# A change to a kernel

A Trainium2 kernel in raw Bass. Each change is traced through the code before it is run; then its result is given, and at the end why.

## The kernel

This version passes the check below. Parts that the changes do not touch are left out, as marked.

~~~python
from contextlib import ExitStack
import concourse.bass as bass
from concourse import mybir
F32 = mybir.dt.float32
F32R = mybir.dt.float32r
F16 = mybir.dt.float16
I32 = mybir.dt.int32
U32 = mybir.dt.uint32
U16 = mybir.dt.uint16
ALU = mybir.AluOpType
ACT = mybir.ActivationFunctionType
AX = mybir.AxisListType
N, D, TT, PT = 625, 1024, 5, 125
NP, NH = 628, 314
# ... lines 15 to 31 left out
    def at(self, *key):
        return (None, 0) if self.counting else self.value[key]
# ... lines 34 to 36 left out
        self.count, self.passed, self.regs, self.parts = {}, {}, {}, 0
    def wait_ge(self, *reached):
        for sem, value in reached:
            if value and self.passed.get(sem.name, 0) < value:
                self.e.wait_ge(sem, value)
                self.passed[sem.name] = value
# ... lines 43 to 45 left out
        for key in keys:
            self.points.put(key, sem, value)
        return sem, n
    def mark(self, *key):
        return self.step(self.sem, 1, [key] if key else [])
# ... lines 51 to 54 left out
    def before(self, sem):
        return sem, self.count.get(sem.name, 0)
# ... lines 57 to 66 left out
def program(nc, ctx, A, out):
    points = Points()
    at = points.at
# ... lines 70 to 78 left out
    P1 = R0 + 40960
# ... lines 80 to 86 left out
    def place(name, shape, dt, offset):
        assert offset + size_of(shape, dt) <= TOP, (name, offset + size_of(shape, dt) - TOP)
        return nc.alloc_sbuf_tensor_at(name, shape, dt, offset=offset)
# ... lines 90 to 96 left out
    def bank(i, n=1):
        return PS[:, i * 512:(i + n) * 512]
    def scratch(name, shape, dt=F32):
        return nc.dram_tensor(name, shape, dt, kind="Internal").ap()
    def cols(t):
# ... lines 102 to 109 stand in the diff
    activations = sem("activations")
# ... lines 111 to 118 left out
    bdmask = const("bdmask", [128, 130], F32)
# ... lines 120 to 133 left out
    def declare(ap, parts=4):
# ... lines 135 to 158 left out
    Wgnn, Wk1 = [], []
# ... lines 160 to 164 left out
    Ws3, We1, We2, We3 = [], [], [], []
# ... lines 166 to 188 left out
        first, ring = [r for r in RINGS if r[0] <= i][-1]
# ... lines 190 to 210 left out
    def move_rows(x, out, in_, sem, *key):
        x.e.dma_start(out[0:112], in_[0:112]).then_inc(*x.step(sem, 16, []))
        x.e.dma_start(out[112:PT], in_[112:PT]).then_inc(*x.lands(sem, *key))
# ... lines 214 to 233 left out
                v.e.tensor_tensor(LOW[p][:, 0:w], RAW[p][:, 0:w], high_of(i)[:, 0:w], ALU.subtract).then_inc(*v.step(signal, 1, [("low", i)]))
    def rows(p, dst, xh, xl, xs, part, kts, first, last):
        wh, wl = high_of(part), LOW[PLACE_OF[part]]
        p.wait_ge(at("high", part), at("low", part))
        for j, kt in enumerate(kts):
            c = slice(512 * j, 512 * j + 512)
            p.e.matmul(dst, xh[:, kt, xs], wh[:, c], start=first and j == 0, stop=False)
            p.e.matmul(dst, xh[:, kt, xs], wl[:, c], start=False, stop=False)
            ins = p.e.matmul(dst, xl[:, kt, xs], wh[:, c], start=False, stop=last and j == len(kts) - 1)
# ... lines 243 to 249 stand in the diff
            if keys:
                ins.then_inc(*p.marks(*keys))
    def turn_tile(p, b, x, *key):
        ps = bank(b, 2).rearrange("p (k c) -> p k c", k=8)[:, :, 0:PT]
        for k in range(8):
            ins = p.e.transpose(ps[:, k, :], x[:, k * 128:(k + 1) * 128], ident[0:PT, 0:PT])
        ins.then_inc(*p.mark(*key))
    def high_tile(a, b, hi, *key):
        ps = bank(b, 2).rearrange("p (k c) -> p k c", k=8)[:, :, 0:PT]
        a.e.activation(hi, ps, ACT.Copy).then_inc(*a.mark(*key))
    def low_tile(v, b, hi, lo, *key):
        ps = bank(b, 2).rearrange("p (k c) -> p k c", k=8)[:, :, 0:PT]
# ... lines 262 to 264 left out
        e.tensor_scalar(w.bitcast(I32), x.bitcast(I32), 1, None, op0=ALU.arith_shift_right).then_inc(*v.mark())
# ... lines 266 to 296 left out
    XTH = place("xt_high", [128, 8, 640], F32R, R0)
    XTL = place("xt_low", [128, 8, 640], F32R, R0 + 20480)
# ... lines 299 to 309 left out
    TMP = [place(f"tmp{i}", [PT, 512], F32, P1 + 70688 + 2048 * i) for i in range(2)]
# ... lines 311 to 327 left out
    lohr = place("e_lohr", [1, 4, NB], F32, P1 + 67456)
    bnd = place("e_bnd", [1, 4 * NB], I32, P1 + 74784)
    many = const("many", [1, 2], F32)
    manyi = const("many_int", [1, 1], I32)
    mt = const("sel_tmp", [128, 24], F32)
    dis = const("rsqrt_degree", [PT, TT], F32)
    deg = const("degree", [PT, TT], F32)
# ... lines 335 to 343 stand in the diff
    xsem = [sem(f"x_sem{t}") for t in range(TT)]
# ... lines 345 to 370 left out
    def fill_half_tensor(p, n, half):
        of, w, h, t = FILL[n]
        b = 4 + n % 2
        if half == 0:
            p.wait_ge(at("xl", "x", t), at("pads"))
            if n > 1:
                p.wait_ge(at("fill out", n - 2))
            elif n == 0:
# ... lines 379 to 385 stand in the diff
    def fill_out_vector(v, n):
# ... lines 387 to 394 left out
    def fill_out_scalar(a, n):
        of, w, h, t = FILL[n]
        i, sl = n % 2, slice(512 * h, 512 * h + 512)
        tmp = TMP[i][:, :]
# ... lines 399 to 407 left out
        a.e.activation(tmp, dst, ACT.Relu, scale=-1.0).then_inc(*a.mark())
        a.wait_ge(a.last)
        a.e.activation(tmp, tmp, ACT.Exp, scale=-1.0).then_inc(*a.mark())
        a.e.activation(dst, dst, ACT.Relu).then_inc(*a.mark(*key))
    def fill_out_gpsimd(g, n):
# ... lines 413 to 421 left out
        if of == "root":
            sl, tmp = slice(512 * h, 512 * h + 512), TMP[n % 2][:, :]
# ... lines 424 to 432 left out
    def start_tensor(p):
# ... lines 434 to 443 left out
        p.wait_ge(at("pads"))
        for j, part in enumerate(Wk[0]):
            if j == 3:
# ... lines 447 to 453 stand in the diff
        fill(2)
# ... lines 455 to 511 left out
            high_tile(a, TURN_BANK[t], XTH[:, :, seat(t)], "xh", "x", t)
# ... lines 513 to 578 left out
            low_tile(v, TURN_BANK[t], XTH[:, :, seat(t)], XTL[:, :, seat(t)], "xl", "x", t)
# ... lines 580 to 712 left out
        e.scalar_tensor_tensor(sel(1), sel(3), float(N), sel(1), op0=ALU.mult, op1=ALU.add).then_inc(*v.mark())
# ... lines 714 to 716 left out
        e.tensor_copy(tokm[:, :], sel(4)).then_inc(*v.mark("tokens"))
# ... lines 718 to 725 left out
    def start_gpsimd(g):
# ... lines 727 to 749 left out
        e.iota(tidi[:, :], [[128, 2]], base=0, channel_multiplier=1).then_inc(*g.mark("tid iota"))
        g.wait_ge(g.last)
        e.iota(bsti[:, :], [[128, NB]], base=0, channel_multiplier=0).then_inc(*g.mark())
# ... lines 753 to 756 left out
            e.memset(looks[:, i, 0:1], float(least)).then_inc(*g.mark(*("looks",) if i else ()))
# ... lines 758 to 767 stand in the diff
        e = g.e
# ... lines 769 to 771 left out
        e.iota(eqi[:, :], [[1, 128]], base=0, channel_multiplier=-1).then_inc(*g.mark("order iota"))
# ... lines 773 to 787 left out
    def edges_sync(s):
        for b in range(NB):
# ... lines 790 to 792 left out
            if b % 4 == 3:
                stg = STG[c % 2]
                s.wait_ge(at("copied", b), s.before(asem[c % 2]), s.before(csem[c % 2]))
                s.e.dma_start(cntd[:, 64 * c:64 * c + 64].unsqueeze(0), stg[0:1, 0, :, :]).then_inc(*s.lands(csem[c % 2], "counts stored", c))
                move_rows(s, adj.rearrange("p m r d -> p (m r) d")[:, :, 64 * c:64 * c + 64], stg[1:PT + 1, :, :, :].rearrange("p m r d -> p (m r) d"), asem[c % 2], "adj stored", c)
# ... lines 798 to 801 left out
        pass
# ... lines 803 to 825 stand in the diff
        g.e.dma_start(m.BQ[:, :], A[f"{m.p}_bq"]).then_inc(*g.lands(m.bq_sem, "bias q", m.p))
    def mixer_tensor(p, m, x_ok, banks_ok, kv_ready, head_rows):
        e = p.e
        p.wait_ge(*x_ok)
        for q in range(8):
            h, mb = divmod(q, 4)
            b = 2 * (q % 2)
            p.wait_ge(*[at("q min", m.p, q - 2)] if q > 1 else banks_ok)
            for part in m.wq[h]:
                p.wait_ge(at("high", part), at("low", part))
                wh, wl = high_of(part), LOW[PLACE_OF[part]]
                for j in range(2):
                    kt = 2 * (part % 4) + j
# ... lines 839 to 845 stand in the diff
                    ins.then_inc(*p.marks(*keys))
        kvp = bank(4, 4).rearrange("p (a c) -> p a c", a=8)
        p.wait_ge(*kv_ready)
# ... lines 849 to 875 stand in the diff
                head_rows(p, h, t)
    def mixer_scalar(a, m, before, out_rows, beside=lambda q: None):
        e = a.e
# ... lines 879 to 890 stand in the diff
        high_parts(a, ahead(a, m.wo[0][0], 0))
        for t in range(TT):
            a.wait_ge(at("turned", m.p, t))
            high_tile(a, AO_BANK[t], m.OH[:, :, seat(t)], "xh", m.p, t)
# ... lines 895 to 898 left out
    def mixer_vector(v, m, before, denominator, out_rows):
        e = v.e
# ... lines 901 to 920 stand in the diff
        for t in range(TT):
            for g in range(2):
                ps = bank(2 * g, 2).rearrange("p (a c) -> p a c", a=4)
                n = m.nrm[g][:, :].rearrange("p (a c) -> p a c", a=4)
                v.wait_ge(at("heads", m.p, t, g))
# ... lines 926 to 929 left out
                e.tensor_tensor(m.AO[t % 2][:, 512 * g:512 * g + 512].rearrange("p (a c d) -> p a c d", a=4, c=2),
                                ps[0:PT, :, 0:128].rearrange("p a (c d) -> p a c d", c=2),
                                n.unsqueeze(3).to_broadcast([PT, 4, 2, 64]), ALU.mult).then_inc(*v.mark("heads out", m.p, t, g))
# ... lines 933 to 935 left out
        for h in range(2):
            for t in range(TT):
                low_parts(v, ahead(v, m.wo[h][0], t, m.more[h] if t == TT - 1 else 1))
# ... lines 939 to 945 stand in the diff
    lnx = const("x_twice", [PT, 2, TT], F32)
    def counted():
        return [at("adj stored", 8), at("adj stored", 9), at("counts stored", 8), at("counts stored", 9), at("own column"), at("root stored", 28), at("root stored", 29), at("k", 9)]
    def mix0_tensor(p):
        mixer_tensor(p, M0, [at("xl", "x", 4), at("pads")], [at("copied", 39)],
                     [at("k", 9), at("fill out", 19), at("ones v"), at("fill out", 28), at("fill out", 29)], lambda p, h, t: None)
        p.wait_ge(at("own column"), at("xl", "L0_mix", 4))
        p.e.transpose(bank(5)[:, 0:128], eqm[:, :], ident[:, :]).then_inc(*p.mark("column turned"))
    def mix0_scalar(a):
        def beside(q):
# ... lines 956 to 960 left out
    def mix0_vector(v):
        e = v.e
        def out_rows(v, h, t):
            sl, n = slice(512 * h, 512 * h + 512), TT * h + t
            v.wait_ge(at("o", "L0_mix", n), at("x base", n))
            e.tensor_tensor(XB[:, t, sl], XB[:, t, sl], bank(n % 4)[0:PT, :], ALU.add).then_inc(*v.mark("o out", "L0_mix", n))
        e.tensor_scalar(lnx[:, 0, :], rstd[:, :], 1.0, None, op0=ALU.add).then_inc(*v.mark())
        e.scalar_tensor_tensor(lnx[:, 1, :], lnmv[:, :, 0], -1.0, rstd[:, :], op0=ALU.mult, op1=ALU.mult).then_inc(*v.mark("x twice"))
        mixer_vector(v, M0, counted(), ALU.max, out_rows)
        v.wait_ge(at("column turned"))
        e.scalar_tensor_tensor(eqm[:, :], bank(5)[:, 0:128], sel(6), lower[:, :], op0=ALU.is_equal, op1=ALU.mult).then_inc(*v.mark())
        v.wait_ge(v.last)
        e.tensor_reduce(sel(7), eqm[:, :], axis=AX.X, op=ALU.max).then_inc(*v.mark())
        v.wait_ge(v.last)
# ... lines 975 to 980 stand in the diff
                g.e.tensor_tensor(x, x, BO[:, :], ALU.add).then_inc(*g.mark("x base", TT * h + t))
    def mix0_sync(s):
        s.wait_ge(*counted())
        for t in range(TT):
            move_rows(s, XB[:, t, :], A["x"][t * PT:(t + 1) * PT, :], xbs[t], "x again", t)
# ... lines 986 to 1089 left out
        ps = bank(6, 2).rearrange("p (m c) -> p m c", c=128)[0:PT, 0:TT, 0:PT]
# ... lines 1091 to 1095 left out
        ps = bank(6, 2).rearrange("p (m c) -> p m c", c=128)[0:PT, 0:TT, 0:PT]
# ... lines 1097 to 1142 left out
    UTH = place("ut_high", [128, 8, 640], F32R, G0)
    UTL = place("ut_low", [128, 8, 640], F32R, G0 + 20480)
    XG = [place(f"x_tile{i}", [PT, D], F32, SPARE + 4096 * i) for i in range(2)]
    BG = place("bias_g", [PT, D], F32, SPARE + 12288)
# ... lines 1147 to 1150 left out
    bg_sem = sem("bg_sem")
# ... lines 1152 to 1158 stand in the diff
            rows_tile(p, t, parts, XTH, XTL, t, "z begun", h, t, last=False)
# ... lines 1160 to 1177 left out
        high_tile(a, 6, UTH[:, :, seat(t)], "xh", "u", t)
# ... lines 1179 to 1196 left out
        low_tile(v, 6, UTH[:, :, seat(t)], UTL[:, :, seat(t)], "xl", "u", t)
        v.wait_ge(at("x tile", t))
        normalize(v, t, XG[t % 2][:, :], XG[t % 2][:, :], rstd, "xg", t)
    def gated_vector(v, h, t):
        n = TT * h + t
        i, sl = n % 4, slice(512 * h, 512 * h + 512)
# ... lines 1203 to 1226 left out
    def load_acc(g, n):
        h, t = divmod(n, TT)
        g.wait_ge(at("x1", n - 4) if n > 3 else at("u", 79), g.before(aps[n % 4]))
        g.e.dma_start(AP_[n % 4][:, :], acc[t * PT:(t + 1) * PT, 512 * h:512 * h + 512]).then_inc(*g.lands(aps[n % 4], "acc in", n))
# ... lines 1231 to 1236 stand in the diff
        for n in range(4, 10):
# ... lines 1238 to 1255 left out
    x1s = [sem(f"x1_sem{t}") for t in range(TT)]
# ... lines 1257 to 1281 left out
    def node_logits(p, f, t, dst, xh, xl, xs, *key, beside=None):
        w = dst.shape[-1]
        kts = 1024 // w
        parts = Wnode[f]
        for j, part in enumerate(parts):
            wh, wl = high_of(part), LOW[PLACE_OF[part]]
            p.wait_ge(at("high", part), at("low", part))
            last = j == len(parts) - 1
            for k in range(kts):
                c = slice(w * k, w * k + w)
                for n, (x, y) in enumerate(((xh, wh), (xh, wl), (xl, wh))):
                    ins = p.e.matmul(dst, x[:, kts * j + k, xs], y[:, c], start=j == 0 and k == 0 and n == 0, stop=last and k == kts - 1 and n == 2)
            keys = ([("used", part)] if t == TT - 1 else []) + ([key] if last else [])
            if keys:
                ins.then_inc(*p.marks(*keys))
            if beside and j == beside[0]:
                beside[1]()
# ... lines 1299 to 1327 left out
        e, ps = p.e, bank(b)
# ... lines 1329 to 1337 left out
        e, ps, m = v.e, bank(b), TT * n
# ... lines 1339 to 1348 left out
        ps = bank(b)
# ... lines 1350 to 1354 left out
    def route_rows_vector(v, name, fs, b):
        v.wait_ge(at("tokens", name))
        for i, f in enumerate(fs):
            o, tmp = bank(b)[:, 192 + 32 * i:216 + 32 * i], stmp[:, 8 * i:8 * i + 8]
# ... lines 1359 to 1362 left out
            v.e.tensor_tensor(OUTI[f][:, :], tmp, o[:, 0:8], ALU.add).then_inc(*v.mark("rows", f))
# ... lines 1364 to 1384 left out
    def nodes_tensor(p):
        def turn(t, bank_ok):
            p.wait_ge(at("xn1", t), bank_ok)
# ... lines 1388 to 1397 stand in the diff
            for k in range(8):
# ... lines 1399 to 1416 left out
        decide_qv(3, beside=(0, lambda: route_tokens_tensor(p, "k", 1, 4)))
        decide_qv(4, beside=(2, first_rows))
# ... lines 1419 to 1421 left out
            high_tile(a, 6 - 2 * (t % 2), XTH[:, :, seat(t)], "xh", "xn1", t)
# ... lines 1423 to 1438 left out
            low_tile(v, 6 - 2 * (t % 2), XTH[:, :, seat(t)], XTL[:, :, seat(t)], "xl", "xn1", t)
# ... lines 1440 to 1558 left out
        def __init__(self, first, end, table, gelu, picked=(), kept=None):
# ... lines 1560 to 1576 left out
        raw, parts = ((BR1, B1), (BR2, B2))[layer]
# ... lines 1578 to 1580 left out
        raw, high, low = bias_slices(layer, n)
# ... lines 1582 to 1586 left out
        raw, high, low = bias_slices(layer, n)
# ... lines 1588 to 1596 left out
    def leaves_tensor(p, run, free, within, between):
# ... lines 1598 to 1612 left out
        def first(n):
            xh, xl = rows_of_group(n)
# ... lines 1615 to 1690 left out
        def parts(n, layer, ps):
            for k, part in enumerate(ps):
                high_parts(a, min(part + 5, run.split_end))
                if n % 2 == 0 and k == bias_turn(n, layer):
                    bias_high(a, run, layer, n)
        opening(a, turn_rows)
        if run.first not in run.picked:
# ... lines 1698 to 1739 left out
        v.e.tensor_scalar(LM[n % 2][:, :].rearrange("p (a l) -> p a l", a=2), some, LF[f][:, g:g + 1], None, op0=ALU.is_equal).then_inc(*v.mark("mask", n))
# ... lines 1741 to 1745 left out
        v.e.tensor_tensor(XGL[0][:, ks, :], picked_rows(half), XGH[0][:, ks, :], ALU.subtract).then_inc(*v.marks(("picked low", half), *[("xl", "g", 24)] if half else []))
    def leaf_rows_low(v, n):
        ps = bank(rows_bank(n), 2).rearrange("p (k c) -> p k c", k=8)
        v.wait_ge(at("xh", "g", n))
        xh, xl = rows_of_group(n)
        v.e.tensor_tensor(xl[:, :, :], ps, xh[:, :, :], ALU.subtract).then_inc(*v.mark("xl", "g", n))
    def leaves_vector(v, run, before, within, between):
        e = v.e
        def parts(n, layer, ps):
            for k, part in enumerate(ps):
                low_parts(v, min(part + 5, run.split_end))
                if n % 2 == 0 and k == bias_turn(n, layer):
                    bias_low(v, run, layer, n)
# ... lines 1759 to 1839 left out
        ps = bank(3)
# ... lines 1841 to 1864 left out
        ps = bank(3)
# ... lines 1866 to 1878 left out
        ps = bank(3)
# ... lines 1880 to 1942 left out
        first = "kqvf".index(fs[0])
# ... lines 1944 to 1972 left out
    ETH = [place(f"et_high{i}", [PT, TT, 126], F32R, R0 + 49152 + 5056 * i) for i in range(2)]
    ETL = [place(f"et_low{i}", [PT, TT, 126], F32R, R0 + 49152 + 5056 * i + 2528) for i in range(2)]
# ... lines 1975 to 1998 left out
        first = "kqvf".index(f) * 8
# ... lines 2000 to 2040 left out
                route_ranks_tensor(p, "qv", 2, 2, at("right k", 4))
            if u == 4:
                route_tokens_tensor(p, "qv", 2, 2)
# ... lines 2044 to 2051 left out
        ps = bank(b, 2)[0:PT, :].rearrange("p (k c) -> p k c", c=128)[:, 0:TT, 0:PT]
# ... lines 2053 to 2059 left out
    def attend_tensor(p, t, ks):
        xh, xl, b = ETH[t % 2], ETL[t % 2], attention_bank(t)
# ... lines 2062 to 2084 left out
        for half in halves:
# ... lines 2086 to 2142 left out
        high_tile(a, q_bank(t), QTH[:, :, 0:PT], "xh", "q", t)
# ... lines 2144 to 2176 left out
                high_tile(a, 0, KTH[:, :, cols(t)], "xh", "k", t)
# ... lines 2178 to 2198 left out
            high_tile(a, 0, YTH[t % 2][:, :, 0:PT], "xh", "y", t)
# ... lines 2200 to 2219 left out
        ps = bank(2, 2)[0:PT, :].rearrange("p (a c) -> p a c", a=2)[:, :, 0:NH]
# ... lines 2221 to 2224 left out
        v.e.tensor_reduce(m, ps, axis=AX.XY, op=ALU.max).then_inc(*v.mark())
# ... lines 2226 to 2229 left out
        low_tile(v, q_bank(t), QTH[:, :, 0:PT], QTL[:, :, 0:PT], "xl", "q", t)
# ... lines 2231 to 2258 left out
                low_tile(v, 0, KTH[:, :, cols(t)], KTL[:, :, cols(t)], "xl", "k", t)
# ... lines 2260 to 2277 left out
            low_tile(v, 0, YTH[t % 2][:, :, 0:PT], YTL[t % 2][:, :, 0:PT], "xl", "y", t)
# ... lines 2279 to 2373 left out
    def attention_sync(s):
        scored = at("score", 4)
# ... lines 2376 to 2449 left out
    M1 = mixer_buffers("L1_mix", P1 + 20480, Wq1, Wo1, (4, 4))
    def gnn_bank(n):
        return 6 + n % 2 if n < TT else n % 4
    def f_stored():
        return [at("y stored", 29), at("y stored", 30), at("rows cleared")]
    def x2_free():
        return [at("x2 normal", 4), at("xl", "x2", 4)] + [at("x2 stored", t) for t in range(TT)]
    def graph_tensor(p):
# ... lines 2458 to 2461 left out
        def gnn(h, t):
# ... lines 2463 to 2466 left out
            rows_tile(p, t, Wgnn[h], XTH, XTL, gnn_bank(n), "gnn", n)
        def base():
# ... lines 2469 to 2471 left out
        def merge(t):
            b = MERGED[t]
            p.wait_ge(at("y out", 31), at("row of slot"), at("x2", t - 2) if t > 1 else at("right f", 4))
            for h in range(2):
                ins = p.e.matmul(bank(b + h)[0:PT, :], PUT[:, cols(t)], YKEPT[:, 512 * h:512 * h + 512], start=t > 0, stop=True)
# ... lines 2477 to 2485 stand in the diff
            for t in ts:
                n = TT * h + t
                p.wait_ge(at("k1 out", n - 4) if n > 3 else at("gnn out", 4) if n == 2 else at("gnn out", 3) if n == 3 else at("xl", "x2", 4))
                rows_tile(p, t, Wk1[h], XTH, XTL, 4 + t % 4, "k1", n)
# ... lines 2490 to 2526 left out
    def graph_scalar(a):
# ... lines 2528 to 2533 left out
            high_tile(a, 4, XTH[:, :, seat(t)], "xh", "x2", t)
        def gnn(h, t):
# ... lines 2536 to 2573 left out
    def graph_vector(v):
# ... lines 2575 to 2582 left out
            low_tile(v, 4, XTH[:, :, seat(t)], XTL[:, :, seat(t)], "xl", "x2", t)
        def gnn(h, t):
# ... lines 2585 to 2600 left out
        def keys(h, ts=range(TT)):
            for t in ts:
                n, sl = TT * h + t, slice(512 * h, 512 * h + 512)
# ... lines 2604 to 2616 left out
            e.tensor_tensor(X2[:, t, :], X2[:, t, :] if t else XQ[0][:, :], bank(MERGED[t], 2)[0:PT, :], ALU.add).then_inc(*v.mark("x2", t))
# ... lines 2618 to 2644 left out
    def graph_gpsimd(g):
        e = g.e
        def keys(h):
            for t in range(TT):
# ... lines 2649 to 2651 left out
                e.tensor_tensor(dst, dst, TMP[t % 2][:, :], ALU.add).then_inc(*g.mark("k1 rows", n))
        def store(h):
# ... lines 2654 to 2667 stand in the diff
        bias_rows(g, GB[:, :], A["L1_gnn_b"][512:1024], "bias gnn", 1)
# ... lines 2669 to 2671 left out
        g.wait_ge(at("sum", 1, 4))
# ... lines 2673 to 2692 left out
    x3s = [sem(f"x3_sem{t}") for t in range(TT)]
# ... lines 2694 to 2700 left out
        high_tile(a, 4 + 2 * (t % 2), XTH[:, :, seat(t)], "xh", "x4", t)
    def low_fourth(v, t):
        v.wait_ge(at("xh", "x4", t))
        low_tile(v, 4 + 2 * (t % 2), XTH[:, :, seat(t)], XTL[:, :, seat(t)], "xl", "x4", t)
# ... lines 2705 to 2711 left out
        mixer_tensor(p, M1, [at("xl", "x2", 4), at("pads 2")], [at("v1 out", 9)],
                     [at("k1 rows", 9), at("v1 out", 9), at("ones v1"), at("k1 out", 9)], head_rows)
# ... lines 2714 to 2729 left out
    def mix1_vector(v):
# ... lines 2731 to 2736 left out
        def out_rows(v, h, t):
            n, sl = TT * h + t, slice(512 * h, 512 * h + 512)
# ... lines 2739 to 2741 left out
            v.wait_ge(at("o", "L1_mix", n), at("x3 base", t))
            e.tensor_tensor(X3[:, t, sl], X3[:, t, sl], bank(n % 4)[0:PT, :], ALU.add).then_inc(*v.mark("o out", "L1_mix", n))
# ... lines 2744 to 2746 left out
                fourth(max(t - 1, 0), t + 1)
# ... lines 2748 to 2753 stand in the diff
    def mix1_sync(s):
        s.wait_ge(at("heads out", "L1_mix", 4, 1), *[at("acc1 stored", h, j) for h in range(2) for j in range(TT)])
        for t in range(TT):
            move_rows(s, X3[:, t, :], acc1[t * PT:(t + 1) * PT, :], x3s[t], "x3 in", t)
# ... lines 2758 to 2771 left out
    SHTH, SHTL = [keep_at(n, [128, 4, 640], F32R, o) for n, o in (("sh_high", 40960), ("sh_low", 51200))]
# ... lines 2773 to 2786 left out
    ZTH, ZTL = [keep_at(n, [128, 4, 128], F32R, o) for n, o in (("zt_high", 114688), ("zt_low", 116736))]
# ... lines 2788 to 2791 left out
    SO = keep_at("shared_out", [PT, TT, D], F32, 18944)
# ... lines 2793 to 2807 left out
    def shared_tensor(p):
# ... lines 2809 to 2823 left out
        for k in range(8):
# ... lines 2825 to 2830 stand in the diff
            b = 2 * j + x % 2
            p.wait_ge(at("expert bias"), at("s2 out", ((3, 4), (1, 2))[j][x]) if x < 2 else at("m", x - 2) if j else at("g", x - 2))
            e.matmul(bank(b), ONE8[:, x, :], EB[j][:, :], start=True, stop=False)
            for k, part in enumerate(parts):
# ... lines 2835 to 2838 left out
                else:
                    ins = rows(p, bank(b), XMH, XML, EVERY, part, (2 * k, 2 * k + 1), False, k == 3)
                ins.then_inc(*p.marks(("used", part), *[("expert", j, x)] if k == 3 else []))
# ... lines 2842 to 2849 stand in the diff
        def third(x):
            p.wait_ge(at("zl", x), at("xl", "x4", 3))
            for h in range(2):
                for k, part in enumerate(We3[x][h]):
                    ins = rows(p, bank(6 + h), ZTH, ZTL, EVERY, part, (2 * k, 2 * k + 1), x == 0 and k == 0, x == 7 and k == 1)
                    ins.then_inc(*p.marks(("used", part), *[("third", x, h)] if k else []))
        def turn_shared(t):
            ps = bank(5).rearrange("p (k c) -> p k c", k=4)[:, :, 0:PT]
            p.wait_ge(at("sh", t), at("shl", t - 1) if t else at("chosen low"))
            for k in range(4):
                ins = e.transpose(ps[:, k, :], S1[t][:, 128 * k:128 * k + 128], ident[0:PT, 0:PT])
# ... lines 2861 to 2869 stand in the diff
        for x in range(8):
            expert_rows(0, x, We1[x])
            if x > 1:
                turn_z(x - 1)
# ... lines 2874 to 2882 left out
            if x == 3:
                p.wait_ge(at("token columns"), at("shl", 4))
                for t in range(TT):
                    ins = e.matmul(bank(5)[0:PT, 2 * t:2 * t + 2], OHM[:, cols(t)].bitcast(F32), swo[:, :], start=True, stop=True)
                ins.then_inc(*p.mark("scale sums"))
# ... lines 2888 to 2900 stand in the diff
                ins.then_inc(*p.mark("last", n))
    def shared_scalar(a):
# ... lines 2903 to 2911 left out
        for t in range(TT):
# ... lines 2913 to 2917 left out
            if t == 2:
                a.wait_ge(at("chosen turned"), *x3_whole())
                e.activation(XMW[:, :, :], bank(4, 2).rearrange("p (k c) -> p k c", k=8), ACT.Copy).then_inc(*a.mark("chosen whole"))
                e.activation(XMH[:, :, :], bank(4, 2).rearrange("p (k c) -> p k c", k=8), ACT.Copy).then_inc(*a.mark("chosen high"))
        a.wait_ge(at("scored"))
        e.activation(sc[:, :], sc[:, :], ACT.Sigmoid).then_inc(*a.mark("sigmoid"))
    def experts_scalar(a):
        e = a.e
        def parts(ps):
            for part in ps:
# ... lines 2928 to 2934 stand in the diff
        high_shared(0)
# ... lines 2936 to 2959 left out
        for h in range(2):
            sl = slice(512 * h, 512 * h + 512)
# ... lines 2962 to 2973 left out
        v.e.tensor_tensor(SHTL[:, :, seat(t)], bank(5).rearrange("p (k c) -> p k c", k=4)[:, :, 0:PT], SHTH[:, :, seat(t)], ALU.subtract).then_inc(*v.mark("shl", t))
# ... lines 2975 to 3009 left out
        e.tensor_tensor(sc[:, :], bank(4)[:, 0:10], MGB[:, 0:10], ALU.add).then_inc(*v.mark("scored"))
# ... lines 3011 to 3037 left out
    def experts_vector(v):
        e = v.e
        def parts(ps):
            for part in ps:
# ... lines 3042 to 3048 stand in the diff
            v.wait_ge(at("expert", 1, x), at("g", x))
# ... lines 3050 to 3060 left out
        def shared_3(h, t):
            sl = slice(512 * h, 512 * h + 512)
            so = SO[:, t, sl]
# ... lines 3064 to 3068 left out
            e.scalar_tensor_tensor(so, so, scl[:, t:t + 1], X3L[t % 2][:, sl], op0=ALU.mult, op1=ALU.add).then_inc(*v.mark("so", h, t))
        for x in range(8):
# ... lines 3071 to 3086 left out
            if x == 2:
# ... lines 3088 to 3091 left out
                e.memset(swo[:, 1:2], 1.0).then_inc(*v.mark("token columns"))
            if x == 3:
                ps = bank(5)[0:PT, 0:10].rearrange("p (t c) -> p t c", c=2)
                v.wait_ge(at("scale sums"))
                e.tensor_scalar(scl[:, :], ps[:, :, 1], -1.0, 1.0, op0=ALU.mult, op1=ALU.add).then_inc(*v.mark())
                v.wait_ge(v.last)
                e.tensor_tensor(scl[:, :], scl[:, :], ps[:, :, 0], ALU.add).then_inc(*v.mark("token scale"))
# ... lines 3099 to 3107 stand in the diff
            e.tensor_tensor(ER[:, sl], bank(6 + h), ER[:, sl], ALU.add).then_inc(*v.mark("expert rows", h))
# ... lines 3109 to 3115 stand in the diff
    def shared_gpsimd(g):
        e = g.e
        g.wait_ge(*[at("x3 base", t) for t in range(TT)])
# ... lines 3119 to 3121 left out
        for x, n, key in ((SLG, "s_ln_g", "shared scale"), (SLB, "s_ln_b", "shared shift"), (ELG, "sel_ln_g", "norm scale"), (ELB, "sel_ln_b", "norm bias")):
# ... lines 3123 to 3128 stand in the diff
        for t in range(TT):
            u = S1[t][:, :]
            g.wait_ge(g.last, at("s normal", t), at("shared scale"))
            e.tensor_tensor(u, u, SLG[:, :], ALU.mult).then_inc(*g.mark())
            g.wait_ge(g.last, at("shared shift"))
            e.tensor_tensor(u, u, SLB[:, :], ALU.add).then_inc(*g.mark("sh", t))
        g.wait_ge(at("expert index"), at("s2 sum", 4))
        e.indirect_dma_start(out=ER[:, :], **rows_of(A["L1_ffn_eb3"], expert[:, 0:1])).then_inc(*g.lands(er_sem, "expert bias 3"))
        bias_rows(g, SB3[:, :], A["L1_ffn_sb3"], "bias s3")
    def shared_sync(s):
# ... lines 3139 to 3145 left out
        def back(h, t):
            i, sl = t % 2, slice(512 * h, 512 * h + 512)
            s.wait_ge(at("so", h, t - 2) if t > 1 else at("so", 0, 4 if t == 0 else 3) if h else at("shared turned", 4), s.before(x3l_sem[i]))
            move_rows(s, X3L[i][:, sl], x3d[t * PT:(t + 1) * PT, sl], x3l_sem[i], "x3 back", h, t)
# ... lines 3150 to 3153 left out
        back(0, 4)
# ... lines 3155 to 3164 stand in the diff
        edges_tensor(p)
# ... lines 3166 to 3312 left out
~~~

## The check

Each version is built for the chip and then run in the instruction-level simulator with its race detector on. The run must end, and the outputs must be finite and agree with the reference within bounds. A version can fail by a data race, a semaphore race, a deadlock, NaN or inf, wrong values, a read of memory that it has not written, or a refusal by the build. The simulator fills memory that was never written with NaN and refuses most reads of bytes that still belong to an earlier tile. The race detector takes semaphore waits and drains, with what follows from them, as order. Queue order serves between TensorE's matmuls and transposes, except in the row-tile case below; on another engine it does not order a compute instruction's write after an earlier compute instruction's read, whatever the distance. It also counts as data races, when nothing orders them, two engines on one PSUM bank and 32-partition quadrant, reads included; two matmuls from different row tiles of one tiling mode into one bank and quadrant; and two Pool instructions in which different Q7 cores both read or both write the same 16 partitions, the cores being counted from each operand's start partition. A wait on an engine's compute instruction covers its earlier compute instructions. Most reads of SBUF or PSUM bytes last written under another tensor's name are refused, padding included.

## Change 1, to the kernel above

~~~diff
--- before.py
+++ after.py
@@ -102,8 +102,12 @@
         return slice(t * PT, (t + 1) * PT)
     def seat(t):
         return slice(t * 128, t * 128 + PT)
-    def seats(a, b):
-        return slice(a * 128, b * 128)
+    def wide(t):
+        return slice(t * 128, t * 128 + 128)
+    def clear_pads(g, high, low, *key):
+        for x in (high, low):
+            g.wait_ge(g.last)
+            g.e.memset(x[:, :, :].rearrange("p k (t c) -> p (k t) c", c=128)[:, :, PT:128].bitcast(F32), 0.0).then_inc(*g.mark(*key if x is low else ()))
     def bc(ap, n):
         return ap.unsqueeze(2).to_broadcast([ap.shape[0], ap.shape[1], n])
     products = sem("products")
@@ -243,7 +247,7 @@
         return ins
     def rows_tile(p, t, parts, xh, xl, b, *key, first=True, last=True):
         for j, part in enumerate(parts):
-            ins = rows(p, bank(b)[0:PT, :], xh, xl, seat(t), part, (2 * j, 2 * j + 1), first and j == 0, last and j == 3)
+            ins = rows(p, bank(b), xh, xl, wide(t), part, (2 * j, 2 * j + 1), first and j == 0, last and j == 3)
             keys = [("used", part)] if t == TT - 1 else []
             if j == 3:
                 keys.append(key)
@@ -335,9 +339,9 @@
     rc = const("one_over_count", [PT, TT, 8], F32)
     mi = const("sel_int", [128, 2], I32)
     tokm = const("sel_token", [128, 1], U32)
-    eqm = place("sel_equal", [128, 128], F32, P1 + 75776)
-    eqi = place("sel_order", [128, 128], I32, P1 + 75776)
-    lower = place("sel_lower", [128, 128], F32, P1 + 76288)
+    eqm = place("sel_equal", [128, 128], F32, P1 + 76160)
+    eqi = place("sel_order", [128, 128], I32, P1 + 76160)
+    lower = place("sel_lower", [128, 128], F32, P1 + 76672)
     rev8 = const("sel_rev", [128, 8], F32)
     EI = [EI0, EI1]
     NE = [128, 36]
@@ -379,7 +383,7 @@
                 p.wait_ge(at("ident"))
         for j in (2 * half, 2 * half + 1):
             part = w[h][j]
-            ins = rows(p, bank(b)[0:PT, :], XTH, XTL, seat(t), part, (2 * j, 2 * j + 1), j == 0, j == 3)
+            ins = rows(p, bank(b), XTH, XTL, wide(t), part, (2 * j, 2 * j + 1), j == 0, j == 3)
             keys = ([("used", part)] if t == TT - 1 else []) + ([("fill", n)] if j == 3 else [])
             if keys:
                 ins.then_inc(*p.marks(*keys))
@@ -447,7 +451,7 @@
                 turn(2)
             for n in range(2):
                 p.wait_ge(at("xl", "x", n))
-                ins = rows(p, bank(4 + n)[0:PT, :], XTH, XTL, seat(n), part, (2 * j, 2 * j + 1), j == 0, j == 3)
+                ins = rows(p, bank(4 + n), XTH, XTL, wide(n), part, (2 * j, 2 * j + 1), j == 0, j == 3)
                 if j == 3:
                     ins.then_inc(*p.mark("fill", n))
         turn(3)
@@ -758,10 +762,7 @@
         mixer_gpsimd(g, M0)
         for h in range(2):
             bias_rows(g, BKV[h][:, :], A["L0_mix_bk"][512 * h:512 * h + 512], "bias k", h)
-        g.wait_ge(g.last)
-        e.memset(XTH[:, :, :].rearrange("p k (t c) -> p (k t) c", c=128)[:, :, PT:PT + 1].bitcast(F32), 0.0).then_inc(*g.mark())
-        g.wait_ge(g.last)
-        e.memset(XTL[:, :, :].rearrange("p k (t c) -> p (k t) c", c=128)[:, :, PT:PT + 1].bitcast(F32), 0.0).then_inc(*g.mark("pads"))
+        clear_pads(g, XTH, XTL, "pads")
         for n in range(4):
             fill_out_gpsimd(g, n)
     def edges_gpsimd(g):
@@ -803,23 +804,16 @@
     def mixer_buffers(p, base, wq, wo, more):
         m = Mixer()
         m.p, m.wq, m.wo, m.more = p, wq, wo, more
-        m.QT = place(f"q_cols_{p}", [128, 8, NP], F32, base + 20800)
-        m.KV = place(f"kv_{p}", [128, 8, 130], F32, base + 40896)
-        m.tmp = [place(f"q_tmp{i}_{p}", [128, NP], F32, base + 45056 + 2528 * i) for i in range(2)]
+        m.QT = place(f"q_cols_{p}", [128, 8, 640], F32, base + 20800)
+        m.KV = place(f"kv_{p}", [128, 8, 130], F32, base + 41280)
+        m.tmp = [place(f"q_tmp{i}_{p}", [128, 2, 320], F32, base + 45440 + 2560 * i) for i in range(2)]
         m.BQ = const(f"bias_q_{p}", [128, 8], F32)
-        m.AO = [place(f"ao{i}_{p}", [PT, D], F32, base + 45056 + 4096 * i) for i in range(2)]
+        m.AO = [place(f"ao{i}_{p}", [PT, D], F32, base + 45440 + 4096 * i) for i in range(2)]
         m.nrm = [const(f"norm{i}_{p}", [PT, 8], F32) for i in range(2)]
         m.OH = place(f"ao_high_{p}", [128, 8, 640], F32R, base - 20480)
         m.OL = place(f"ao_low_{p}", [128, 8, 640], F32R, base)
         m.bq_sem = sem(f"bq_{p}")
         return m
-    TILES = ((0, 3), (3, 5))
-    def tokens(half):
-        a, b = TILES[half]
-        return slice(PT * a, PT * b)
-    def tokens_of(half, ps):
-        a, b = TILES[half]
-        return ps[:, 0:(PT + 1) * (b - a)].rearrange("p (t c) -> p t c", c=PT + 1)
     M0 = mixer_buffers("L0_mix", P1 + 20480, Wq, Wo, (4, 2))
     AO_BANK = (6, 4, 6, 4, 4)
     def mixer_gpsimd(g, m):
@@ -839,7 +833,7 @@
                     c = slice(512 * j + 128 * mb, 512 * j + 128 * mb + 128)
                     for n, (w, x) in enumerate(((wh, XTH), (wh, XTL), (wl, XTH))):
                         for half in range(2):
-                            ins = e.matmul(tokens_of(half, bank(b + half)), w[:, c], x[:, kt, seats(*TILES[half])].rearrange("p (t c) -> p t c", c=128)[:, :, 0:PT + 1],
+                            ins = e.matmul(bank(b + half)[:, 0:320], w[:, c], x[:, kt, 320 * half:320 * half + 320],
                                            start=part % 4 == 0 and j == 0 and n == 0, stop=part % 4 == 3 and j == 1 and n == 2)
                 keys = ([("used", part)] if mb == 3 else []) + ([("q", m.p, q)] if part % 4 == 3 else [])
                 if keys:
@@ -849,27 +843,27 @@
         for a in range(8):
             for t in range(TT):
                 ins = e.matmul(kvp[:, a, 0:130], KN[:, t, 128 * a:128 * a + 128], VN[:, t, a, :], start=t == 0, stop=t == TT - 1)
-        ins.then_inc(*p.mark("kv", m.p))
+            if a % 4 == 3:
+                ins.then_inc(*p.mark("kv", m.p, a // 4))
         def turn(t):
             p.wait_ge(at("heads out", m.p, t, 1))
             if t > 1:
                 p.wait_ge(at("xl", m.p, t - 2 if t < 4 else 3))
             turn_tile(p, AO_BANK[t], m.AO[t % 2], "turned", m.p, t)
-        p.wait_ge(at("qt", m.p, 7), at("kv masked", m.p))
+        p.wait_ge(at("qt", m.p, 7))
         for t in range(TT):
             for g in range(2):
-                if t:
-                    p.wait_ge(at("heads out", m.p, t - 1, g))
+                p.wait_ge(at("heads out", m.p, t - 1, g) if t else at("kv masked", m.p, g))
                 ps = bank(2 * g, 2).rearrange("p (a c) -> p a c", a=4)
                 for a in range(4):
-                    ins = e.matmul(ps[0:PT, a, 0:130], m.QT[:, 4 * g + a, cols(t)], m.KV[:, 4 * g + a, :], start=True, stop=True)
+                    ins = e.matmul(ps[0:PT, a, 0:130], m.QT[:, 4 * g + a, seat(t)], m.KV[:, 4 * g + a, :], start=True, stop=True)
                 ins.then_inc(*p.mark("heads", m.p, t, g))
             if t:
                 turn(t - 1)
         for h in range(2):
             for t in range(TT):
                 n = TT * h + t
-                p.wait_ge(at("xl", m.p, t), at("o out", m.p, n - 4) if n > 3 else at("heads out", m.p, 4, n // 2))
+                p.wait_ge(at("pads o", m.p), at("xl", m.p, t), at("o out", m.p, n - 4) if n > 3 else at("heads out", m.p, 4, n // 2))
                 rows_tile(p, t, m.wo[h], m.OH, m.OL, n % 4, "o", m.p, n)
                 if n == 0:
                     turn(4)
@@ -879,12 +873,12 @@
         a.wait_ge(at("bias q", m.p))
         for q in range(8):
             b = 2 * (q % 2)
-            tmp = m.tmp[q % 2][:, 0:N]
+            ps = bank(b, 2).rearrange("p (a c) -> p a c", a=2)[:, :, 0:320]
+            qt = m.QT[:, q, :].rearrange("p (a c) -> p a c", a=2)
+            tmp = m.tmp[q % 2][:, :, :]
             high_parts(a, ahead(a, m.wq[q // 4][0], q % 4 if q % 4 < 3 else 4))
             a.wait_ge(at("q", m.p, q), *before)
-            for half in range(2):
-                s = tokens(half)
-                e.activation(m.QT[:, q, s].rearrange("p (t c) -> p t c", c=PT), tokens_of(half, bank(b + half))[:, :, 0:PT], ACT.Relu, bias=m.BQ[:, q:q + 1]).then_inc(*a.mark(*("q relu", m.p, q) if half else ()))
+            e.activation(qt, ps, ACT.Relu, bias=m.BQ[:, q:q + 1]).then_inc(*a.mark("q relu", m.p, q))
             a.wait_ge(at("q min", m.p, q))
             e.activation(tmp, tmp, ACT.Exp).then_inc(*a.mark("q exp", m.p, q))
             beside(q)
@@ -901,20 +895,23 @@
         v.wait_ge(at("bias q", m.p))
         for q in range(8):
             b = 2 * (q % 2)
-            qt, tmp = m.QT[:, q, 0:N], m.tmp[q % 2][:, 0:N]
+            ps = bank(b, 2).rearrange("p (a c) -> p a c", a=2)[:, :, 0:320]
+            qt = m.QT[:, q, :].rearrange("p (a c) -> p a c", a=2)
+            tmp = m.tmp[q % 2][:, :, :]
             low_parts(v, ahead(v, m.wq[q // 4][0], q % 4 if q % 4 < 3 else 4))
             v.wait_ge(at("q relu", m.p, q), *before)
             if q > 1:
                 v.wait_ge(at("qt", m.p, q - 2))
-            for half in range(2):
-                s = tokens(half)
-                e.tensor_scalar(tmp[:, s].rearrange("p (t c) -> p t c", c=PT), tokens_of(half, bank(b + half))[:, :, 0:PT], m.BQ[:, q:q + 1], 0.0, op0=ALU.add, op1=ALU.min).then_inc(*v.mark(*("q min", m.p, q) if half else ()))
+            e.tensor_scalar(tmp, ps, m.BQ[:, q:q + 1], 0.0, op0=ALU.add, op1=ALU.min).then_inc(*v.mark("q min", m.p, q))
             v.wait_ge(at("q exp", m.p, q))
             e.tensor_tensor(qt, qt, tmp, ALU.add).then_inc(*v.mark("qt", m.p, q))
         low_parts(v, ahead(v, m.wo[0][0], 0))
         kvp = bank(4, 4).rearrange("p (a c) -> p a c", a=8)
-        v.wait_ge(at("kv", m.p), at("head mask"))
-        e.tensor_tensor(m.KV[:, :, :], kvp[:, :, 0:130], bdmask[:, :].unsqueeze(1).to_broadcast([128, 8, 130]), ALU.mult).then_inc(*v.mark("kv masked", m.p))
+        v.wait_ge(at("head mask"))
+        for g in range(2):
+            heads = slice(4 * g, 4 * g + 4)
+            v.wait_ge(at("kv", m.p, g))
+            e.tensor_tensor(m.KV[:, heads, :], kvp[:, heads, 0:130], bdmask[:, :].unsqueeze(1).to_broadcast([128, 4, 130]), ALU.mult).then_inc(*v.mark("kv masked", m.p, g))
         def low(t):
             v.wait_ge(at("xh", m.p, t))
             low_tile(v, AO_BANK[t], m.OH[:, :, seat(t)], m.OL[:, :, seat(t)], "xl", m.p, t)
@@ -939,7 +936,7 @@
                 out_rows(v, h, t)
     acc = scratch("x_mixed", [N, D])
     XB = place("x_base", [PT, TT, D], F32, SPARE)
-    BO = place("bias_o", [PT, 512], F32, P1 + 73728)
+    BO = place("bias_o", [PT, 512], F32, P1 + 74112)
     bos = sem("bo_sem")
     abs_ = [sem(f"ab_sem{i}") for i in range(3)]
     xbs = [sem(f"xb_sem{t}") for t in range(TT)]
@@ -975,6 +972,9 @@
         e.tensor_scalar(sel(7), sel(7), -1.0, 1.0, op0=ALU.mult, op1=ALU.add).then_inc(*v.mark("kept"))
     def mix0_gpsimd(g):
         for h in range(2):
+            if h:
+                g.wait_ge(at("kv", "L0_mix", 1))
+                clear_pads(g, M0.OH, M0.OL, "pads o", "L0_mix")
             for t in range(TT):
                 x = XB[:, t, 512 * h:512 * h + 512]
                 g.wait_ge(g.last, at("x scaled", t), at("bias o", h))
@@ -1152,7 +1152,7 @@
     def gate_tensor(p, h, t, top):
         parts = Wgate[h][top]
         if top:
-            p.wait_ge(at("xl", "u", t))
+            p.wait_ge(at("xl", "u", t), at("pads u"))
             rows_tile(p, t, parts, UTH, UTL, t, "z", h, t, first=False)
         else:
             p.wait_ge(at("z out", 0, t) if h else at("u", 75 + t) if t > 2 else at("yl", 79))
@@ -1231,6 +1231,7 @@
     def gates_gpsimd(g):
         for n in range(4):
             load_acc(g, n)
+        clear_pads(g, UTH, UTL, "pads u")
         for t in range(TT):
             g.wait_ge(g.last, at("tanh", t), at("xg", t))
             g.e.tensor_tensor(U[:, t, :], U[:, t, :], XG[t % 2][:, :], ALU.subtract).then_inc(*g.mark("delta", t))
@@ -1388,10 +1389,10 @@
             turn_tile(p, 6 - 2 * (t % 2), XN1[t], "turned", "xn1", t)
         def decide_k(t):
             p.wait_ge(at("xl", "xn1", t), at("right k", t - 2) if t > 1 else at("z out", 1, 3))
-            node_logits(p, "k", t, bank(2 + t % 2)[0:PT, 0:256], XTH, XTL, seat(t), "logits k", t)
+            node_logits(p, "k", t, bank(2 + t % 2)[:, 0:256], XTH, XTL, wide(t), "logits k", t)
         def decide_qv(t, beside=None):
             p.wait_ge(at("xl", "xn1", t), at("right qv", t - 2) if t > 1 else at("z out", 1, 1))
-            node_logits(p, "qv", t, bank(t % 2)[0:PT, :], XTH, XTL, seat(t), "logits qv", t, beside=beside)
+            node_logits(p, "qv", t, bank(t % 2), XTH, XTL, wide(t), "logits qv", t, beside=beside)
         def first_rows():
             ps = bank(rows_bank(0), 2).rearrange("p (k c) -> p k c", k=8)
             p.wait_ge(at("rows in", 0), at("xl", "xn1", 4))
@@ -2477,9 +2478,9 @@
             ins.then_inc(*p.mark("merged", t))
         def gnn_half(t, half):
             if half == 0:
-                p.wait_ge(at("xl", "x2", t), *[at("gnn out", t - 2)] if t > 1 else [at("y out", 31), at("gelu", 31)])
+                p.wait_ge(at("pads 2"), at("xl", "x2", t), *[at("gnn out", t - 2)] if t > 1 else [at("y out", 31), at("gelu", 31)])
             for j in (2 * half, 2 * half + 1):
-                ins = rows(p, bank(gnn_bank(t))[0:PT, :], XTH, XTL, seat(t), Wgnn[0][j], (2 * j, 2 * j + 1), j == 0, j == 3)
+                ins = rows(p, bank(gnn_bank(t)), XTH, XTL, wide(t), Wgnn[0][j], (2 * j, 2 * j + 1), j == 0, j == 3)
             if half:
                 ins.then_inc(*p.mark("gnn", t))
         def keys(h, ts=range(TT)):
@@ -2654,14 +2655,12 @@
             for j in range(TT):
                 g.wait_ge(at("sum out", h, j), g.before(sgo[j % 4]))
                 e.dma_start(acc1[j * PT:(j + 1) * PT, 512 * h:512 * h + 512], SG[j % 4][:, :]).then_inc(*g.lands(sgo[j % 4], "acc1 stored", h, j))
+        g.wait_ge(*f_stored(), at("y out", 31))
+        clear_pads(g, XTH, XTL, "pads 2")
         for t in range(1, TT):
             g.wait_ge(g.last, at("x1 added", t), at("f back", t), *[at("shift", t - 2)] if t > 1 else [])
             e.tensor_tensor(X2[:, t, :], X2[:, t, :], XQ[t][:, :], ALU.add).then_inc(*g.mark("f added", t))
         bias_rows(g, GB[:, :], A["L1_gnn_b"][0:512], "bias gnn", 0)
-        g.wait_ge(g.last, *f_stored(), at("y out", 31))
-        e.memset(XTH[:, :, :].rearrange("p k (t c) -> p (k t) c", c=128)[:, :, PT:PT + 1].bitcast(F32), 0.0).then_inc(*g.mark())
-        g.wait_ge(g.last)
-        e.memset(XTL[:, :, :].rearrange("p k (t c) -> p (k t) c", c=128)[:, :, PT:PT + 1].bitcast(F32), 0.0).then_inc(*g.mark("pads 2"))
         g.wait_ge(*x2_free())
         bias_rows(g, BK1[:, :], A["L1_mix_bk"], "bias k1")
         g.wait_ge(at("gnn out", 4))
@@ -2748,6 +2747,8 @@
         mixer_vector(v, M1, graph_done(), ALU.add, out_rows)
     def mix1_gpsimd(g):
         mixer_gpsimd(g, M1)
+        g.wait_ge(at("kv", "L1_mix", 1))
+        clear_pads(g, M1.OH, M1.OL, "pads o", "L1_mix")
         for t in range(TT):
             g.wait_ge(g.last, at("x3 in", t), at("bias o1"))
             g.e.tensor_tensor(X3[:, t, :], X3[:, t, :], BO1[:, :], ALU.add).then_inc(*g.mark("x3 base", t))
@@ -2825,6 +2826,8 @@
             for n, (x, w) in enumerate(((XMH, WGH), (XMH, WGL), (XML, WGH))):
                 ins = p.e.matmul(bank(4)[:, 0:10], x[:, k, :], w[:, k, :], start=k == 0 and n == 0, stop=k == 7 and n == 2)
         ins.then_inc(*p.mark("scores"))
+    def z_columns(x):
+        return bank(0 if x == 7 else 4).rearrange("p (k c) -> p k c", k=4)
     def experts_tensor(p):
         e = p.e
         def expert_rows(j, x, parts, between=None):
@@ -2842,8 +2845,8 @@
                 if between and k == 2:
                     between()
         def turn_z(x):
-            ps = bank(4).rearrange("p (k c) -> p k c", k=4)
-            p.wait_ge(at("z rows", x), at("so sum", x // 4, 4) if x in (3, 7) else at("zl", x - 1) if x else at("scored"))
+            ps = z_columns(x)
+            p.wait_ge(at("z rows", x), at("g", 6) if x == 7 else at("so sum", 0, 4) if x == 3 else at("zl", x - 1) if x else at("scored"))
             for k in range(4):
                 ins = e.transpose(ps[:, k, :], H1[x % 2][:, 128 * k:128 * k + 128], ident[:, :])
             ins.then_inc(*p.mark("z turned", x))
@@ -2861,9 +2864,9 @@
             ins.then_inc(*p.mark("shared turned", t))
         def shared_3(h, t):
             b = 4 + t % 2
-            p.wait_ge(at("shl", t), at("so sum", h, t - 2) if t > 1 else at("zl", 4 * h + 2) if t == 0 else at("so sum", 0, 3) if h else at("token scale"))
+            p.wait_ge(at("pads sh"), at("shl", t), at("so sum", h, t - 2) if t > 1 else at("zl", 4 * h + 2) if t == 0 else at("so sum", 0, 3) if h else at("token scale"))
             for k, part in enumerate(Ws3[h]):
-                ins = rows(p, bank(b)[0:PT, :], SHTH, SHTL, seat(t), part, (2 * k, 2 * k + 1), k == 0, k == 1)
+                ins = rows(p, bank(b), SHTH, SHTL, wide(t), part, (2 * k, 2 * k + 1), k == 0, k == 1)
                 keys = ([("used", part)] if t == TT - 1 else []) + ([("s3", h, t)] if k else [])
                 if keys:
                     ins.then_inc(*p.marks(*keys))
@@ -2888,13 +2891,14 @@
             if x in (3, 7):
                 for t in range(TT):
                     shared_3(x // 4, t)
-        turn_z(7)
+                    if (x, t) == (7, 1):
+                        turn_z(7)
         third(7)
-        for t in range(TT):
-            for h in range(2):
-                n = 2 * t + h
+        for h in range(2):
+            for t in range(TT):
+                n = TT * h + t
                 b = n % 6
-                before = [at("g", 6), at("g", 7), at("m", 6), at("m", 7), at("zl", 7), at("so sum", 1, 3)]
+                before = [at("zl", 7), at("g", 7), at("m", 6), at("m", 7), at("so sum", 1, 4), at("so sum", 1, 3)]
                 p.wait_ge(at("em", h), at("out sum", n - 6) if n > 5 else before[b])
                 for k, m in enumerate((EMH, EML)):
                     ins = e.matmul(bank(b)[0:PT, :], OHM[:, cols(t)], m[:, 512 * h:512 * h + 512], start=k == 0, stop=k == 1)
@@ -2928,7 +2932,7 @@
                 high_parts(a, min(part + 7, len(PART)))
         def high_z(x):
             a.wait_ge(at("z turned", x), at("third", x - 1, 1) if x else at("s2 out", 4))
-            e.activation(ZTH[:, :, :], bank(4).rearrange("p (k c) -> p k c", k=4), ACT.Copy).then_inc(*a.mark("zh", x))
+            e.activation(ZTH[:, :, :], z_columns(x), ACT.Copy).then_inc(*a.mark("zh", x))
         def high_shared(t):
             a.wait_ge(at("shared turned", t), *x3_whole())
             e.activation(SHTH[:, :, seat(t)], bank(5).rearrange("p (k c) -> p k c", k=4)[:, :, 0:PT], ACT.Copy).then_inc(*a.mark("shh", t))
@@ -3042,7 +3046,7 @@
                 low_parts(v, min(part + 7, len(PART)))
         def low_z(x):
             v.wait_ge(at("zh", x))
-            e.tensor_tensor(ZTL[:, :, :], bank(4).rearrange("p (k c) -> p k c", k=4), ZTH[:, :, :], ALU.subtract).then_inc(*v.mark("zl", x))
+            e.tensor_tensor(ZTL[:, :, :], z_columns(x), ZTH[:, :, :], ALU.subtract).then_inc(*v.mark("zl", x))
         def hidden(x):
             i = x % 2
             u, st = H1[i][:, :], est[:, i, :]
@@ -3099,9 +3103,8 @@
             if x in (3, 7):
                 for t in range(TT):
                     shared_3(x // 4, t)
-                if x == 7:
-                    parts(Ws3[1])
-        low_z(7)
+                    if (x, t) == (7, 1):
+                        low_z(7)
         for h in range(2):
             sl = slice(512 * h, 512 * h + 512)
             v.wait_ge(at("third", 7, h), at("expert bias 3"))
@@ -3109,7 +3112,7 @@
             v.wait_ge(at("em high", h))
             e.scalar_tensor_tensor(EML[:, sl], ER[:, sl], se[:, 21:22], EMH[:, sl], op0=ALU.mult, op1=ALU.subtract).then_inc(*v.mark("em", h))
         for n in range(2 * TT):
-            t, h = divmod(n, 2)
+            h, t = divmod(n, TT)
             so = SO[:, t, 512 * h:512 * h + 512]
             v.wait_ge(at("last", n), at("so", h, t))
             e.tensor_tensor(so, so, bank(n % 6)[0:PT, :], ALU.add).then_inc(*v.mark("out sum", n))
@@ -3123,6 +3126,7 @@
             bias_rows(g, x[:, :], A["L1_ffn_" + n], key)
         g.wait_ge(*x4_done(), at("tokens"))
         e.indirect_dma_start(out=XMR[:, :], **rows_of(x4d, tokm[:, 0:1])).then_inc(*g.lands(xm_sem, "chosen in"))
+        clear_pads(g, SHTH, SHTL, "pads sh")
         for j in range(2):
             g.wait_ge(g.last)
             e.memset(EB[j][:, :].bitcast(F32), 0.0).then_inc(*g.mark(*("expert zero",) if j else ()))
@@ -3155,10 +3159,12 @@
         load_parts(s, len(PART))
         for t in range(TT):
             back(1, t)
-        for t in range(TT):
-            s.wait_ge(at("out sum", 2 * t), at("out sum", 2 * t + 1), s.before(x3s[t]))
-            move_rows(s, out[t * PT:(t + 1) * PT, :], SO[:, t, :], x3s[t], "out", t)
-        s.wait_ge(*[at("out", t) for t in range(TT)])
+        for h in range(2):
+            for t in range(TT):
+                sl, landed = slice(512 * h, 512 * h + 512), (x3s, x1s)[h][t]
+                s.wait_ge(at("out sum", TT * h + t), s.before(landed))
+                move_rows(s, out[t * PT:(t + 1) * PT, sl], SO[:, t, sl], landed, "out", h, t)
+        s.wait_ge(*[at("out", h, t) for h in range(2) for t in range(TT)])
     def tensor(e):
         p = Engine("tensor", e, points, products)
         start_tensor(p)
~~~

### Trace

1. Hunks in order, without judgement.
- `seats` goes; `wide(t)` (128 columns) and `clear_pads` (two Pool memsets of columns 125..127) arrive.
- `rows_tile`, `fill_half_tensor` and `start_tensor`: output is `bank(b)` on 128 partitions, stationary operand `wide(t)`.
- `eqm`, `eqi`, `lower` and `BO` move up 384 bytes.
- First pads: `clear_pads(g, XTH, XTL, "pads")`.
- `mixer_buffers`: QT is 640 wide, `tmp` is [128,2,320], KV, tmp and AO move; `tokens` helpers go.
- Mixer q phase: 320 columns per half; one relu and one min instead of two each.
- kv is signalled and masked in two groups; heads use `seat(t)`; o waits "pads o".
- `mix0_gpsimd`, `gates_gpsimd`, `graph_gpsimd`, `mix1_gpsimd` and `shared_gpsimd` gain or move pads, with waits for them.
- `node_logits` callers `decide_k` and `decide_qv` use 128 rows.
- `turn_z(7)` moves to bank 0, after `shared_3(1,1)`; vector's `parts(Ws3[1])` goes; the final loop becomes h-major; output is stored by halves on `x3s` and `x1s`.

2. `clear_pads` shapes. XTH is [128,8,640]; the view `(k t) c` merges strides 640 and 128 with 5*128 = 640, giving [128,40,3]. SHTH gives [128,20,3]. Seats write 0..124 of each 128, pads 125..127, so the two together fill what `wide(t)` reads; `wide(4)` is 512:640, inside. Each memset waits `g.last`, and the key sits on the low one, so it covers both. The F32 bitcast is the form already used on these tensors.

3. Who has cleared what before each wide read? `start_tensor` has `p.wait_ge(at("pads"))` before its fills; `fill_half_tensor` waits it too. UTH waits "pads u", OH "pads o", SHTH "pads sh", x2 "pads 2" in `gnn_half`, before any later gnn or k1. The x and xn1 contents of XTH share the first pads, since the printed `high_tile` calls write seats only and no other tensor is written over those bytes between them.

4. PSUM with 128 rows instead of 125: partitions 0..124 already touched all four quadrants, so zero regions and collision scope stay the same. Readers still take `[0:PT]` where printed.

5. q phase. Half 0: x columns 0..319 go to `bank(b)[:, 0:320]`, 1280 bytes; half 1: 320..639 to bank b+1. `ps` takes `[:, :, 0:320]` of two banks; `qt` splits 640 as 2 x 320, so QT column j is XTH column j, and heads read `seat(t)`, e.g. t=2: 256..380. That matches. KV and K, V use natural rows, unaffected. At q=2, the tensor engine waits "q min" 0, which follows "q relu" 0, so banks 0 and 1 are free. `tmp` is fully written by the min before Exp reads it.

6. Mixer bytes, base = P1+20480. QT 20800..41280, KV 41280..45440, tmp 45440..50560, AO 45440..53632, ending at P1+74112. BO is 74112..76160, eqm to 76672, lower to 77184. These chain without overlap. `bnd` at P1+74784 lay under the old BO as well. What else lies at P1+76800..77184 is left out.

7. Does a mixer tmp newly meet TMP? `TMP[0]` is P1+70688..72736. The old tmp1 ended at P1+70592; the new one spans 68480..71040, so 352 bytes overlap. For M0, both engines wait `*before`, that is `counted()` with root stored 28 and 29 and k 9. Those follow the last adds of TMP, so M0 closes. For M1 the guard is `graph_done()`, left out; "k1 rows" 9 reads TMP[0] on Pool. The vector write of tmp1 for q=1 is safe only if that list reaches k1 rows. It cannot be decided from the printed lines; this stays as a risk.

8. kv by groups: heads 0..3 are banks 4 and 5, heads 4..7 banks 6 and 7. Vector masks the first pair while TensorE writes the second: different banks. The t=0 heads wait "kv masked" g. `turn(0)` writes banks 6 and 7 after "heads out" 0,1, which follows both masks. All printed consumers of the kv keys are changed.

9. OH/OL pads wait "kv" 1. That is the last read of KN and VN, should those lie beneath OH and OL, and the only other writers are the seats. Deadlock in mix0? Pool's h=0 adds wait x scaled and bias o; then it waits kv, which needs no Pool work from that loop. The o rows wait pads; h=1 "x base" follows. No cycle in the printed lines.

10. "pads 2" moves before "f added". It waits `f_stored()` and "y out" 31, the same named waits as before. XTH tile 0 seats span the whole region while f additions may still be due, so X2 or XQ cannot lie there. "pads u" follows `load_acc`, whose n=0 waits "u" 79.

11. "pads sh": Pool waits `x4_done()`, while the scalar seat writes wait `x3_whole()`. Could SHTH's bytes still hold X3 being stored? `keep_at`, `x4_done` and lines 3119..3121 are left out, so this too stays a risk and not a finding.

12. z at x=7. Bank 0 was last used by expert j=0, x=6 (b = 0); "g" 6 frees it. Tensor: shared (1,0), (1,1), turn_z(7), shared (1,2) waits so sum (1,0). Vector: shared (1,0), (1,1), low_z(7), then (1,2). Scalar's high_z(7) waits z turned 7 and third(6), which sits earlier in the tensor stream as far as printed. No cycle shows. Bank 4's t=0 still waits zl(6).

13. Vector's removed `parts(Ws3[1])`: a call at part p reaches p+7 exclusive. If We3[6] precedes Ws3[1] (two parts) and We3[7] (four), the last We3[6] part already reaches all six. The PART order is left out.

14. Final loop: n=0 bank 0 waits zl 7; n=1 g 7; n=2 m 6; n=3 m 7; n=4 so sum (1,4); n=5 so sum (1,3), with em 1 since h=1, t=0; n=9 waits out sum 3 on bank 3. Vector `divmod(n, TT)` matches. Stores wait `out sum` TT*h+t and each half is written once. `count` belongs to the Engine, so `s.before(x1s[t])` is right only if sync alone used x1s; its users are left out, though `move_rows` on sync is the pattern for x3s and xbs.

15. Weighing: every printed data path, bank and wait closes. The riskiest new access is M1's tmp1 over TMP[0], resting on the unseen `graph_done()`; next come SHTH's early memset and x1s. Of the printed ones, bank 0 for z is riskiest, closed by `at("g", 6) if x == 7` and by `at("zl", 7)`. The forecast is a pass; if not, a data race would be met first.

Verdict before the run: it passes the check (chance of passing: 70 in 100).

### Result

The version passed the check. It also gave the right result on a Trainium2 chip.

## Why change 1 passed

A near version read memory that it had not written, or went out of bounds:

~~~text
RuntimeError: Attempt to read data for sbuf tensor xt_high_127 (id: 84) accessed memory that's potentially conflicting with
  - xg_high0_262 (line 89, 
~~~

From that version to this one:

~~~diff
--- before.py
+++ after.py
@@ -2479,5 +2479,5 @@
         def gnn_half(t, half):
             if half == 0:
-                p.wait_ge(at("xl", "x2", t), *[at("gnn out", t - 2)] if t > 1 else [at("y out", 31), at("gelu", 31)])
+                p.wait_ge(at("pads 2"), at("xl", "x2", t), *[at("gnn out", t - 2)] if t > 1 else [at("y out", 31), at("gelu", 31)])
             for j in (2 * half, 2 * half + 1):
                 ins = rows(p, bank(gnn_bank(t)), XTH, XTL, wide(t), Wgnn[0][j], (2 * j, 2 * j + 1), j == 0, j == 3)
@@ -2656,10 +2656,10 @@
                 g.wait_ge(at("sum out", h, j), g.before(sgo[j % 4]))
                 e.dma_start(acc1[j * PT:(j + 1) * PT, 512 * h:512 * h + 512], SG[j % 4][:, :]).then_inc(*g.lands(sgo[j % 4], "acc1 stored", h, j))
+        g.wait_ge(*f_stored(), at("y out", 31))
+        clear_pads(g, XTH, XTL, "pads 2")
         for t in range(1, TT):
             g.wait_ge(g.last, at("x1 added", t), at("f back", t), *[at("shift", t - 2)] if t > 1 else [])
             e.tensor_tensor(X2[:, t, :], X2[:, t, :], XQ[t][:, :], ALU.add).then_inc(*g.mark("f added", t))
         bias_rows(g, GB[:, :], A["L1_gnn_b"][0:512], "bias gnn", 0)
-        g.wait_ge(g.last, *f_stored(), at("y out", 31))
-        clear_pads(g, XTH, XTL, "pads 2")
         g.wait_ge(*x2_free())
         bias_rows(g, BK1[:, :], A["L1_mix_bk"], "bias k1")
~~~

The fragile place is the graph layer over XTH in `graph_tensor`. `gnn_half` now takes `wide(t)`, so it reads columns t*128 to t*128+127, while the printed `high_tile` and `low_tile` calls fill only the 125 of `seat(t)`. Columns 125 to 127 must be rewritten under XTH's name after other buffers used those bytes; the message names `xg_high0_262` as one.

The rule comes from the check: most reads of bytes last written under another tensor's name are refused, padding included. The near version also cleared these columns, but only after the "f added" loop, and `gnn_half` waited only for "xl" and the bank. Its matmul could therefore reach the pads first, and its read of `xt_high_127` was refused against `xg_high0_262`. The message does not print the reading instruction; `gnn_half` is the likely one, since the two versions differ only there and in the place of the clearing.

Here `p.wait_ge(at("pads 2"), ...)` at half 0 orders every tile's read after both memsets, and half 1 follows on the same queue. Pool clears before its loop, behind `f_stored()` and "y out" 31, so the new wait does not hang on the "f added" work. Whether the wait with the old placement would deadlock was not run.

The near version's stale columns would feed only output partitions 125 to 127, which the printed readers cut off with `[0:PT]`; its chip result was not run.

The trace in hindsight. The forecast was right. Step 3 decided it, by asking who cleared each wide read and naming "pads 2" in `gnn_half`; step 10 added the earlier clearing. Step 10 is wrong that the seats of tile 0 span the whole region: they fill 125 of each 640 columns, so its inference that X2 or XQ "cannot lie there" does not follow, nor do printed placements show it. Step 10 also did not test whether the tensor wait could form a cycle with the "f added" loop. Step 7's end for the old tmp1, P1+70592, is that of its 2528-byte spacing; its 628 floats end at P1+70576, which leaves the new overlap of 352 bytes unchanged. Step 15 ranked M1's tmp1 first, though the near run shows the pads were the tender place.

Steps 7 (`graph_done()`), 11 (`x4_done()`), 12, 13 (PART order) and 14 (users of x1s) rested partly on left-out lines. The pass settles these doubts for the check: the 352-byte overlap, SHTH's early memset and the x1s counts raised no race, and nothing hung.

To carry over. When an operand is widened over padding in a reused buffer, check for each phase that its first wide read waits for a clearing under the same tensor name, and that this clearing does not itself wait on that reader.
